# A change to a kernel

A Trainium2 kernel in raw Bass. Each change is traced through the code before it is run; then its result is given, and at the end why.

## The inputs

From the reference program:

~~~python
kernel_name = 'mk_hybrid_d1_jaxref_r4_1fb269'
~~~

The reference program's inputs, by name, type and shape:

~~~text
L0_attn_a_x: float32 [2, 2048, 256]
L0_attn_a_WQ: float32 [256, 256]
L0_attn_a_bQ: float32 [256]
L0_attn_a_WK: float32 [256, 256]
L0_attn_a_bK: float32 [256]
L0_attn_a_WV: float32 [256, 256]
L0_attn_a_bV: float32 [256]
L0_attn_a_WO: float32 [256, 256]
L0_attn_a_bO: float32 [256]
L0_attn_a_WQr: float32 [16, 16]
L0_attn_a_WKr: float32 [16, 16]
L0_attn_b_A_log: float32 [256, 16]
L0_attn_b_D_param: float32 [256]
L0_attn_b_W_bc: float32 [256, 32]
L0_attn_b_W_dt: float32 [256, 64]
L0_attn_b_W_dtproj: float32 [64, 256]
L0_attn_b_b_dtproj: float32 [256]
L0_ffn_router_w: float32 [64, 256]
L0_ffn_w_gate: float32 [64, 256, 192]
L0_ffn_w_up: float32 [64, 256, 192]
L0_ffn_w_down: float32 [64, 192, 256]
L0_ffn_ws_gate_up: float32 [256, 384]
L0_ffn_ws_down: float32 [192, 256]
~~~

## The kernel

This version passes the check below. Parts that the changes do not touch are left out, as marked.

~~~python
from contextlib import ExitStack
import numpy as np
import concourse.bass as bass
from concourse import mybir
F32 = mybir.dt.float32
BF16 = mybir.dt.bfloat16
I32 = mybir.dt.int32
U32 = mybir.dt.uint32
ALU = mybir.AluOpType
ACT = mybir.ActivationFunctionType
AX = mybir.AxisListType
P = 128
BATCH, SEQ, D = 2, 2048, 256
TOK = BATCH * SEQ
TILES = TOK // P
DC = D // P
HEADS, DK = 16, 16
GT = 4
GROUP = GT * P
GROUPS = TOK // GROUP
KT = SEQ // P
QC = SEQ // GROUP
LN_EPS = 1e-5
BANK = 512
EXPERTS, TOP, CAP, FF = 64, 8, 128, 192
FC, FP = 2, 96
# ... lines 27 to 37 stand in the diff
        self.sems = []
        ctx.callback(self.clear)
    def sb(self, name, shape, dt=F32):
        return self.ctx.enter_context(self.nc.sbuf_tensor(f"{self.tag}_{name}", shape, dt))
    def ps(self, name, shape, dt=F32):
        return self.ctx.enter_context(self.nc.psum_tensor(f"{self.tag}_{name}", shape, dt))
    def sem(self, name):
        self.sems.append(self.nc.alloc_semaphore(f"{self.tag}_{name}"))
# ... lines 46 to 59 left out
    def __init__(self, eng, turn, a=1, b=0, held=None):
        self.eng, self.turn, self.a, self.b = eng, turn, a, b
# ... lines 62 to 73 left out
def v(x):
    return x.value() if isinstance(x, Step) else x
def early(n, k):
    return isinstance(n, int) and n < k
def turns(eng, body, count, ring, first, last):
    assert (last - first) % ring == 0 and first >= 1
    for n in range(first):
        body(n, n % ring, n // ring, count - 1 - n)
    with eng.Fori(0, (last - first) // ring) as i:
        at = Step(eng, i)
        for n in range(first, first + ring):
            body(at * ring + n, n % ring, at + n // ring, count - last)
    for n in range(last, count):
        body(n, n % ring, n // ring, count - 1 - n)
def tile_of(x_sb, t):
    return x_sb[:, bass.ds(t, 1), :].rearrange("p a d -> p (a d)")
# ... lines 90 to 95 left out
def layer_norm_stats(dve, own, rows, stats, mom, var_ready):
    for j, x in enumerate(rows):
# ... lines 98 to 111 left out
def phase_qkv(nc, io, x_sb, v_sb, ident, q_dram, k_dram, sums, table):
    with ExitStack() as ctx:
# ... lines 114 to 126 left out
        xnT = m.sb("xnT", [P, 2, DC, GROUP])
        full = m.sb("full", [P, 2, GROUP])
        rest = m.sb("rest", [P, 2, GROUP])
        parts = m.sb("parts", [P, 2, 4, 3, GROUP], BF16)
        zeros = m.sb("zeros", [P, ROW])
        pT = m.ps("pT", [P, DC, BANK])
        pQK = m.ps("pQK", [P, 4, BANK])
        pV = m.ps("pV", [P, 2, BANK])
        w_in = m.sem("w_in")
        x_in = m.sem("x_in")
        consts = m.sem("consts")
# ... lines 138 to 162 left out
        FIRST, LAST = 2, GROUPS - 2
        @block.sync
        def _(sp):
# ... lines 166 to 168 left out
            def group(n, s, turn, ahead):
                b, col = v(n) // QC, (v(n) % QC) * GROUP
                for j in range(4):
                    sp.wait_ge(parts_ready, v(n * 4 + (j + 1)))
                    side, c2 = (q_dram, k_dram)[j // 2], j % 2
                    dst = side.rearrange("a (b r) n -> r a b n", b=BATCH)
                    sp.dma_start(dst[c2 * P:(c2 + 1) * P, :, bass.ds(b, 1), bass.ds(col, GROUP)]
                                 .rearrange("r a b n -> r a (b n)"), parts[:, s, j, :, :]).then_inc(stored[s], 16)
            turns(sp, group, GROUPS, 2, FIRST, LAST)
# ... lines 178 to 180 left out
        def _(pool):
# ... lines 182 to 197 left out
            turns(pool, group, GROUPS, 2, FIRST, LAST)
        @block.scalar
        def _(act):
# ... lines 201 to 207 left out
            for s in "qk":
                for h in range(P // DK):
                    act.dma_start(wr[s][DK * h:DK * h + DK, DK * h:DK * h + DK], ranks[s]).then_inc(blocks, 16)
# ... lines 211 to 235 left out
            turns(act, group, GROUPS, 2, FIRST, LAST)
            act.wait_ge(cleared, 16 * (len(sums) + 1))
        @block.vector
        def _(dve):
            for n, s in enumerate("qk"):
# ... lines 241 to 252 left out
            def norm(n):
                own = Chain(dve, dve_own, n * OWN_LN)
                rows = [tile_of(x_sb, v(n * GT) + j) for j in range(GT)]
                layer_norm_stats(dve, own, rows, stats, mom, var_ready)
                assert own.n == OWN_LN
# ... lines 258 to 260 left out
                for j in range(GT):
                    dve.tensor_scalar(xn[:, j, :], rows[j], mom[:, 4, j:j + 1], rstd[:, j:j + 1],
                                      ALU.subtract, ALU.mult).then_inc(xn_ready, 1)
            def group(n, s, turn, ahead):
# ... lines 265 to 275 left out
                b = v(n) // QC
                for j in range(2):
                    dve.wait_ge(v_done, v(n * 2 + (j + 1)))
                    kt = (v(n) % QC) * GT + 2 * j
                    dst = v_sb[:, bass.ds(b, 1), :, bass.ds(kt, 2), :]
                    dve.tensor_tensor(dst.rearrange("p b h t d -> p (b h) t d"),
                                      pV[:, j, :].rearrange("p (t h d) -> p h t d", t=2, h=HEADS),
                                      bv[:, :].rearrange("p (h a d) -> p h a d", h=HEADS, a=1)
                                      .to_broadcast([P, HEADS, 2, DK]), ALU.add).then_inc(v_out, 1)
            OWN_LN = 10
            norm(0)
            turns(dve, group, GROUPS, 2, FIRST, LAST)
            dve.wait_ge(v_out, 2 * GROUPS)
        @block.tensor
        def _(pe):
            pe.wait_ge(consts, 5)
            pe.wait_ge(w_in, 96)
            pe.wait_ge(blocks, 16 * 2 * (P // DK))
            for n, s in enumerate("qk"):
# ... lines 295 to 319 left out
            def group(n, s, turn, ahead):
                pe.wait_ge(xnT_ready, v(n + 1))
                for j in range(4):
                    side, c2 = "qk"[j // 2], j % 2
                    if not early(n, 1):
                        pe.wait_ge(part0_ready, v(n * 4 + (j - 3)))
                    for c in range(DC):
                        t = pe.matmul(pQK[:, j, :], wf[side][:, c, c2 * P:(c2 + 1) * P], xnT[:, s, c, :],
# ... lines 328 to 337 left out
                                          w_sb["v"][:, c, :], start=(c == 0), stop=(c == DC - 1))
                    t.then_inc(v_done, 1)
            turn_group(0)
            turns(pe, group, GROUPS, 2, FIRST, LAST)
def phase_attention(nc, v_sb, a_sb, q_dram, k_dram):
    SLOTS = 3
    NH = BATCH * HEADS
    STEPS = QC * KT
# ... lines 346 to 358 stand in the diff
        mx = m.sb("mx", [P, KT])
        nm = m.sb("nm", [P, SHIFT_ROWS, KT], BF16)
        nmT = m.sb("nmT", [SHIFT_ROWS * KT, P], BF16)
        identb = m.sb("identb", [P, P], BF16)
        comb = m.sb("comb", [P, QC, DK + 1])
# ... lines 364 to 374 stand in the diff
        acc_clear = m.sem("acc_clear")
        v_in = m.sem("v_in")
        row_scored = m.sem("row_scored")
        maxed = m.sem("maxed")
        col_scored = m.sem("col_scored")
        expd = m.sem("expd")
        summed = m.sem("summed")
# ... lines 382 to 387 left out
        nmT_ready = m.sem("nmT_ready")
        inverted = m.sem("inverted")
        normed = m.sem("normed")
        block = ctx.enter_context(nc.Block())
        def heads(eng, head, first=FIRST, last=LAST):
            for n in range(first):
                head(n, n % SLOTS, n // SLOTS, NH - 1 - n)
            with eng.Fori(0, (last - first) // SLOTS) as i:
                at = Step(eng, i)
                for n in range(first, first + SLOTS):
                    head(SLOTS * at + n, n % SLOTS, at + n // SLOTS, SLOTS)
            for n in range(last, NH):
# ... lines 400 to 417 stand in the diff
                        sp.wait_ge(summed, v(GR * n - 1))
                    load(n + 2, (s + 2) % SLOTS)
                if ahead >= 1:
                    shift(n + 1, (s + 1) % SLOTS)
            load(0, 0)
            load(1, 1)
            shift(0, 0)
            heads(sp, head)
        @block.gpsimd
        def _(pool):
            make_identity(pool, identb[:, :], consts, 0)
            pool.memset(comb[:, :, :], 0.0).then_inc(consts, 1)
            for c in range(QC):
                pool.wait_ge(consts, 3 + c)
# ... lines 432 to 442 stand in the diff
            def head(n, s, turn, ahead):
                if ahead >= 2:
                    if not start(n):
                        pool.wait_ge(summed, v(GR * n))
                    fetch(n + 2, (s + 2) % SLOTS)
            fetch(0, 0)
            fetch(1, 1)
            heads(pool, head)
        @block.scalar
        def _(act):
# ... lines 453 to 456 left out
                act.activation(acc_sb[:, :], pA[:, :], ACT.Copy).then_inc(acc_out, 1)
            def head(n, s, turn, ahead):
                for g in range(GR):
                    if not (start(n) and g < 2):
                        act.wait_ge(summed, v(GR * n + g - 1))
                    for j in range(HALF):
                        k = HALF * g + j
# ... lines 464 to 470 stand in the diff
        @block.vector
        def _(dve):
            dve.memset(pA[:, :], 0.0).then_inc(acc_clear, 1)
            def maxima(n, s, steps):
                for k in steps:
                    dve.wait_ge(row_scored, v(STEPS * n + k + 1))
                    dve.tensor_reduce(mx4[s][:, k // QC, k % QC:k % QC + 1], pR[:, (s + k) % 3, :],
                                      AX.X, ALU.max).then_inc(maxed, 1)
            def negate(n, s):
                dve.wait_ge(maxed, v(STEPS * n + STEPS))
                dve.tensor_reduce(mx[:, :], mx4[s][:, :, :], AX.X, ALU.max).then_inc(mx_ready, 1)
                dve.wait_ge(mx_ready, v(n + 1))
                dve.wait_ge(nm_turned, v(n))
                dve.tensor_scalar(nm[:, 0, :], mx[:, :], -1.0, None, ALU.mult).then_inc(nm_hi, 1)
                dve.wait_ge(nm_hi, v(n + 1))
                dve.scalar_tensor_tensor(out=nm[:, 1, :], in0=mx[:, :], scalar=-1.0, in1=nm[:, 0, :],
                                         op0=ALU.mult, op1=ALU.subtract).then_inc(nm_ready, 1)
# ... lines 488 to 494 stand in the diff
                dve.reciprocal(rden[:, :, :], O[:, :, :, DK:DK + 1].rearrange("p t c a -> p c (t a)"))\
                   .then_inc(inverted, 1)
                dve.wait_ge(inverted, v(n + 1))
                dst = a_sb[:, :, :, :, :].rearrange("p b h t d -> p (b h) t d")[:, bass.ds(v(n), 1), :, :]
                dve.tensor_tensor(dst.rearrange("p n (c t) d -> p (n c) t d", c=QC),
                                  O[:, :, :, 0:DK].rearrange("p t c d -> p c t d"),
                                  rden[:, :, :].rearrange("p c (t a) -> p c t a", a=1).to_broadcast([P, QC, GT, DK]),
                                  ALU.mult).then_inc(normed, 1)
# ... lines 503 to 518 stand in the diff
            negate(0, 0)
            send(0, 0, 0, first=True)
            maxima(1, 1, range(LEAD))
            heads(dve, head)
            normalise(NH - 1)
# ... lines 524 to 547 stand in the diff
                    if g == 0:
                        pe.wait_ge(v_in, v(n + 1))
                        if not start(n):
                            pe.wait_ge(acc_out, v(n))
                for j in range(QC * half, QC * half + QC):
                    t, c = (HALF * g + j) // QC, j % QC
                    mm = pe.matmul(pA[32 * c:32 * c + DK + 1, :], vh[s][:, t, :],
                                   probs[:, (HALF * g + j) % (2 * HALF), :],
# ... lines 556 to 574 stand in the diff
                if g > 0:
                    values(n, s, g - 1, half)
                elif not start(n):
# ... lines 578 to 606 stand in the diff
        wo = m.sb("wo", [P, DC, D])
        bo = m.sb("bo", [P, D])
        rows = m.sb("rows", [P, 2, GT, D])
        aT = m.sb("aT", [P, 2, DC, GROUP])
        pT = m.ps("pT", [P, DC, BANK])
        pO = m.ps("pO", [P, 2, BANK])
        w_in = m.sem("w_in")
        staged = m.sem("staged")
# ... lines 615 to 625 left out
        def _(pool):
            pool.wait_ge(w_in, 32)
            with pool.Fori(0, GROUPS) as g:
                rows_g = x_sb[:, bass.ds(g * GT, GT), :]
# ... lines 630 to 633 left out
        def _(act):
            def stage(n, s):
                if not early(n, 2):
                    act.wait_ge(turned, v(n - 1))
                src = a_sb[:, bass.ds(v(n) // QC, 1), :, bass.ds((v(n) % QC) * GT, GT), :]
                act.activation(rows[:, s, :, :].rearrange("p t (h d) -> p h t d", d=DK),
# ... lines 640 to 651 left out
        def _(dve):
            def group(n, s, turn, ahead):
                for j in range(2):
                    dve.wait_ge(made, v(n * 2 + (j + 1)))
                    dve.wait_ge(biased, v(n + 1))
                    pair = x_sb[:, bass.ds(v(n * GT) + 2 * j, 2), :]
                    dve.tensor_tensor(pair, pair, pO[:, j, :].rearrange("p (t d) -> p t d", t=2), ALU.add)\
# ... lines 659 to 662 left out
        def _(pe):
            pe.wait_ge(w_in, 32)
            def turn_group(n, s):
# ... lines 666 to 668 left out
                for c in range(DC):
                    for t in range(GT):
                        mm = pe.transpose(pT[:, c, t * P:(t + 1) * P], rows[:, s, t, c * P:(c + 1) * P], ident[:, :])
                mm.then_inc(turned, 1)
            def group(n, s, turn, ahead):
# ... lines 674 to 676 left out
                for j in range(2):
                    if not early(n, 1):
                        pe.wait_ge(added, v(n * 2 + (j - 1)))
                    for t in range(2):
                        for c in range(DC):
                            at = (2 * j + t) * P
                            mm = pe.matmul(pO[:, j, t * D:(t + 1) * D], aT[:, s, c, at:at + P], wo[:, c, :],
                                           start=(c == 0), stop=(c == DC - 1))
                    mm.then_inc(made, 1)
            turn_group(0, 0)
            turns(pe, group, GROUPS, 2, 2, GROUPS - 2)
def phase_route(nc, io, tag, x_sb, ident, table, order, xnT_all):
    G = 4
    N = TILES // G
    HT = TILES // 2
    with ExitStack() as ctx:
# ... lines 693 to 701 left out
        rows = m.sb("rows", [P, 2, G, ROW])
        xnT = m.sb("xnT", [P, DC, GROUP])
# ... lines 704 to 706 left out
        left = m.sb("left", [P, G, EXPERTS])
# ... lines 708 to 714 left out
        pT = m.ps("pT", [P, DC, BANK])
        pL = m.ps("pL", [P, 2, BANK])
        pV = m.ps("pV", [P, BANK])
        VT = pV[:, 0:2 * P]
        w_in = m.sem("w_in")
        consts = m.sem("consts")
# ... lines 721 to 740 left out
        FIRST, LAST = 2, N - 2
        @block.sync
        def _(sp):
            sp.dma_start(rw[:, :], io["router_w"]).then_inc(w_in, 16)
            dst = table[0:TOK, :].rearrange("(h t p) c -> p h t c", p=P, h=2)
            def group(n, s, turn, ahead):
                sp.wait_ge(weights, v(n + 1))
                for h in range(2):
                    sp.dma_start(dst[:, h, bass.ds(v(n * 2), 2), :], rows[:, s, 2 * h:2 * h + 2, :])\
                      .then_inc(stored[s], 16)
            turns(sp, group, N, 2, FIRST, LAST)
# ... lines 752 to 754 left out
        def _(pool):
# ... lines 756 to 760 left out
            turns(pool, group, N, 2, FIRST, LAST)
        @block.scalar
        def _(act):
            def copy_xnT(n):
# ... lines 765 to 768 left out
                act.activation(xnT_all[:, :, bass.ds(v(n * GROUP), GROUP)], pT[:, :, :], ACT.Copy).then_inc(kept, 1)
            def group(n, s, turn, ahead):
# ... lines 771 to 775 left out
                act.activation(ex[:, :, :], less[:, :, :], ACT.Exp).then_inc(exp_ready, 1)
            copy_xnT(0)
            turns(act, group, N, 2, FIRST, LAST)
            act.wait_ge(kept, N)
        @block.vector
        def _(dve):
# ... lines 782 to 790 left out
            def norm(n, s, turn):
# ... lines 792 to 794 left out
                for q in range(G):
                    dve.tensor_scalar(rows[:, s, q, 0:D], tile_of(x_sb, v(n * 2) + HT * (q // 2) + q % 2),
# ... lines 797 to 801 left out
            def group(n, s, turn, ahead):
# ... lines 803 to 821 left out
                for q in range(G):
                    own(dve.match_replace(left[:, q, :], top[:, q, :], lg[:, q, :], NEG))
                own.settle()
                own(dve.tensor_tensor(mask[:, :, :], left[:, :, :], lg[:, :, :], ALU.not_equal))
# ... lines 826 to 828 left out
                rk = rank[:, :].rearrange("p (h t) -> p h t", h=2)[:, :, bass.ds(v(n * 2), 2)]
# ... lines 830 to 841 left out
                assert own.n == OWN_ROUTE
                dve.tensor_tensor(rows[:, s, :, D:ROW], exm[:, :, :],
                                  rden[:, :].rearrange("p (g a) -> p g a", a=1).to_broadcast([P, G, EXPERTS]),
                                  ALU.mult).then_inc(weights, 1)
            def keep_order(n):
                dve.wait_ge(val_turned, v(n + 1))
                dve.tensor_copy(order[:, bass.ds(v(n * 256), 256)], VT).then_inc(val_out, 1)
            moments(0)
            norm(0, 0, 0)
            turns(dve, group, N, 2, FIRST, LAST)
# ... lines 852 to 855 left out
        def _(pe):
            pe.wait_ge(w_in, 16)
            for c in range(DC):
                mm = pe.transpose(pT[:, c, 0:EXPERTS], rw[:, c * P:(c + 1) * P], ident[0:EXPERTS, 0:EXPERTS])
            mm.then_inc(rw_turned, 1)
            pe.wait_ge(rwT_ready, 1)
            def turn_group(n, s):
# ... lines 863 to 865 left out
                for c in range(DC):
                    for q in range(G):
                        mm = pe.transpose(pT[:, c, q * P:(q + 1) * P], rows[:, s, q, c * P:(c + 1) * P], ident[:, :])
                mm.then_inc(turned, 1)
            def logits_of(n, s):
# ... lines 871 to 873 left out
                for q in range(G):
                    for c in range(DC):
                        mm = pe.matmul(pL[:, s, q * EXPERTS:(q + 1) * EXPERTS], xnT[:, c, q * P:(q + 1) * P],
                                       rwT[:, c, :], start=(c == 0), stop=(c == DC - 1))
                mm.then_inc(logits, 1)
            def group(n, s, turn, ahead):
# ... lines 880 to 885 left out
                for j in range(2):
                    mm = pe.transpose(VT[:, j * P:(j + 1) * P], val[:, j, :, :].rearrange("p h e -> p (h e)"),
                                      ident[:, :])
                mm.then_inc(val_turned, 1)
            turn_group(0, 0)
            logits_of(0, 0)
            turns(pe, group, N, 2, FIRST, LAST)
def phase_experts(nc, io, tag, x_sb, ident, order, xnT_all, table, sums):
    R = 6
    LEAD = 4
    HALF = 16 * R // 2
    G = 4
    N = TILES // G
    HT = TILES // 2
    with ExitStack() as ctx:
        m = Mem(nc, ctx, tag)
        firsts = m.sb("firsts", [P, CAP])
        both = m.sb("both", [EXPERTS, 2 * CAP])
# ... lines 904 to 911 left out
        s_gu = m.sb("s_gu", [FP, 2, 2 * FC, GROUP])
        s_hh = m.sb("s_hh", [FP, 2, FC, GROUP])
# ... lines 914 to 925 left out
        pX = m.ps("pX", [P, 2, BANK])
        pG = m.ps("pG", [P, 2, BANK])
        pY = m.ps("pY", [P, 2, BANK])
        pI = m.ps("pI", [P, BANK])
# ... lines 930 to 943 left out
        consts = m.sem("consts")
# ... lines 945 to 956 left out
        FIRST = R + 1
        LAST = FIRST + (EXPERTS - FIRST - LEAD) // R * R
        @block.sync
        def _(sp):
            sp.dma_start(s_wgu[:, :, :], io["ws_gate_up"].rearrange("(c p) n -> p c n", p=P)).then_inc(s_w_in, 16)
            sp.dma_start(s_wd[:, :, :], io["ws_down"].rearrange("(c p) n -> p c n", p=FP)).then_inc(s_w_in, 16)
            def expert(n, s, turn, ahead):
                if isinstance(n, int) and n == R:
# ... lines 965 to 968 left out
                for name, tile in (("w_gate", wg), ("w_up", wu)):
                    sp.dma_start(tile[:, s, :, :], io[name][bass.ds(v(n), 1), :, :]
                                 .rearrange("e (p c) f -> p (e c) f", c=DC)).then_inc(w_in[s], 16)
                sp.dma_start(wd[:, s, :, :], io["w_down"][bass.ds(v(n), 1), :, :]
                             .rearrange("e (p c) f -> p (e c) f", c=FC)).then_inc(w_in[s], 16)
            turns(sp, expert, EXPERTS, R, FIRST, LAST)
        @block.gpsimd
        def _(pool):
# ... lines 977 to 979 left out
            def shared_add(n):
                for h in range(2):
                    pool.wait_ge(s_y_ready, v(n * 2 + (h + 1)))
                    rows = x_sb[:, bass.ds(v(n * 2) + HT * h, 2), :]
                    pool.tensor_tensor(rows, rows, s_y[:, h, :].rearrange("p (t d) -> p t d", t=2), ALU.add)\
# ... lines 985 to 999 left out
            def gather(n, s, turn):
                pool.tensor_tensor(idx[s][:, :], ids[:, bass.ds(v(n), 1)], zero[:, :], ALU.add).then_inc(idx_ready, 1)
# ... lines 1002 to 1005 left out
                pool.indirect_dma_start(out=xg[s][:, :], out_offset=None, in_=table[:, :],
                                        in_offset=bass.IndirectOffsetOnAxis(ap=idx[s][:, 0:1], axis=0))\
                    .then_inc(x_in[s], 16)
            def expert(n, s, turn, ahead):
                if not early(n, 2):
                    pool.wait_ge(summed[s % 2], v(turn * HALF + 16 * (s // 2)))
                if ahead >= LEAD:
                    gather(n + LEAD, (s + LEAD) % R, turn + (s + LEAD) // R)
# ... lines 1014 to 1017 left out
                pool.indirect_dma_start(out=sums[s % 2][:, :],
                                        out_offset=bass.IndirectOffsetOnAxis(ap=idx[s][:, 0:1], axis=0),
# ... lines 1020 to 1060 left out
        def _(dve):
# ... lines 1062 to 1082 left out
            def weigh(n, s, turn):
                dve.wait_ge(down, v(n + 1))
                if not early(n, R):
                    dve.wait_ge(summed[s % 2], v(turn * HALF + (16 * (s // 2 + 1) - HALF)))
# ... lines 1087 to 1099 left out
        def _(pe):
            pe.wait_ge(s_w_in, 32)
            def shared_down(n, s, h):
# ... lines 1103 to 1105 left out
                for q in range(2):
                    for c in range(FC):
                        at = (2 * h + q) * P
                        mm = pe.matmul(pY[:, h, q * D:(q + 1) * D], s_hh[:, s, c, at:at + P], s_wd[:, c, :],
                                       start=(c == 0), stop=(c == FC - 1))
                mm.then_inc(s_down, 1)
            def shared(n, s, turn, ahead):
                for f in range(2 * FC):
                    if not early(n, 1):
                        pe.wait_ge(s_out, v(n * 4 + (f - 3)))
                    for c in range(DC):
                        mm = pe.matmul(s_bank[f], s_wgu[:, c, f * FP:(f + 1) * FP],
                                       xnT_all[:, c, bass.ds(v(n * GROUP), GROUP)],
                                       start=(c == 0), stop=(c == DC - 1))
                    mm.then_inc(s_gated, 1)
# ... lines 1121 to 1129 left out
            def turn_x(n, s, turn):
# ... lines 1131 to 1134 left out
                for c in range(DC):
                    mm = pe.transpose(pX[:, s % 2, c * P:(c + 1) * P], cols[:, c, :], ident[:, :])
                mm.then_inc(turned, 1)
            def down_product(n, s):
# ... lines 1139 to 1141 left out
                for c in range(FC):
                    mm = pe.matmul(pY[:, s % 2, 0:D], hh[:, s % 2, c * P:(c + 1) * P], wd[:, s, c, :],
                                   start=(c == 0), stop=(c == FC - 1))
                mm.then_inc(down, 1)
            def expert(n, s, turn, ahead):
# ... lines 1147 to 1152 left out
                for k, w in enumerate((wg, wu)):
                    cols = w[:, s, :, :].rearrange("p c (f k) -> p c k f", k=FC)
                    for f in range(FC):
                        for c in range(DC):
                            at = (FC * k + f) * P
                            mm = pe.matmul(pG[0:FP, s % 2, at:at + P], cols[:, c, f, :],
                                           xT[:, s % 2, c * P:(c + 1) * P], start=(c == 0), stop=(c == DC - 1))
                mm.then_inc(gated, 1)
# ... lines 1161 to 1165 left out
def phase_merge(nc, tag, x_sb, sums, out):
    with ExitStack() as ctx:
        m = Mem(nc, ctx, tag)
        part = m.sb("part", [P, 2, 2, GT, D])
# ... lines 1170 to 1173 left out
        FIRST, LAST = 2, GROUPS - 2
# ... lines 1175 to 1177 left out
        def _(sp):
            def load(n, s):
                if not early(n, 2):
                    sp.wait_ge(added, v((n - 1) * 2))
                for q in range(2):
                    src = sums[q][0:TOK, :].rearrange("(t p) d -> p t d", p=P)
                    sp.dma_start(part[:, s, q, :, :], group_of(src, n)).then_inc(s_in[s], 16)
# ... lines 1185 to 1194 left out
        def _(dve):
            def group(n, s, turn, ahead):
                dve.wait_ge(s_in[s], v(turn * 32 + 32))
                for q in range(2):
# ... lines 1199 to 1201 left out
                    dve.tensor_tensor(row, row, part[:, s, q, :, :], ALU.add).then_inc(added, 1)
# ... lines 1203 to 1213 left out
STATES, DT_RANK = 16, 64
BC = 2 * STATES
def phase_ssm_in(nc, io, tag, x_sb, sums, ident, xnT, delta, du, bc3, negA, dcol, sel, bc_dram):
    with ExitStack() as ctx:
# ... lines 1218 to 1223 left out
        part = m.sb("part", [P, 2, 2, GT, D])
# ... lines 1225 to 1249 left out
        consts = m.sem("consts")
# ... lines 1251 to 1273 left out
        FIRST, LAST = 2, GROUPS - 2
        def cols(a, n):
            at = bass.ds(v(n * GROUP), GROUP)
            return a[:, :, at] if len(a.shape) == 3 else a[:, at]
        @block.sync
        def _(sp):
            def load(n, s):
                if not early(n, 2):
                    sp.wait_ge(merged, v(n * 2 - 2))
                for q in range(2):
                    src = sums[q][0:TOK, :].rearrange("(t p) d -> p t d", p=P)
                    sp.dma_start(part[:, s, q, :, :], src[:, bass.ds(v(n * GT), GT), :]).then_inc(s_in[s], 16)
# ... lines 1286 to 1295 left out
            def group(n, s, turn, ahead):
# ... lines 1297 to 1299 left out
                sp.dma_start(bc_dram[:, bass.ds(v(n * GROUP), GROUP)], bc_row[:, s, :]).then_inc(row_stored[s], 16)
# ... lines 1301 to 1304 left out
        def _(pool):
            pool.memset(mhalf[:, :], -0.5).then_inc(consts, 1)
            pool.memset(sel[:, :, :], 0.0).then_inc(consts, 1)
# ... lines 1308 to 1312 left out
            def merge(n, s, turn):
                pool.wait_ge(s_in[s], v(turn * 32 + 32))
                rows = x_sb[:, bass.ds(v(n * GT), GT), :]
                for q in range(2):
                    if q:
                        pool.wait_ge(merged, v(n * 2 + 1))
                    pool.tensor_tensor(rows, rows, part[:, s, q, :, :], ALU.add).then_inc(merged, 1)
# ... lines 1320 to 1337 left out
        def _(act):
            act.wait_ge(w_in, 16 * 8)
            act.activation(alog[:, :, :], alog[:, :, :], ACT.Exp).then_inc(a_ready, 1)
# ... lines 1341 to 1343 left out
            def group(n, s, turn, ahead):
# ... lines 1345 to 1366 left out
                act.activation(e[:, :, :], size[:, :, :], ACT.Exp, scale=-1.0).then_inc(e_ready, 1)
# ... lines 1368 to 1430 left out
        def _(pe):
            pe.wait_ge(w_in, 16 * 8)
            def turn_group(n):
# ... lines 1434 to 1436 left out
                for c in range(DC):
                    for q in range(GT):
                        mm = pe.transpose(pT[:, c, q * P:(q + 1) * P], xn[:, q, c * P:(c + 1) * P], ident[:, :])
                mm.then_inc(turned, 1)
            def group(n, s, turn, ahead):
# ... lines 1442 to 1444 left out
                for c in range(DC):
                    mm = pe.matmul(pL[0:DT_RANK, :], wdt[:, c, :], cols(xnT, n)[:, c, :],
                                   start=(c == 0), stop=(c == DC - 1))
                mm.then_inc(projected, 1)
                if not early(n, 1):
                    pe.wait_ge(bc_ready, v(n * 2))
                for c in range(DC):
                    mm = pe.matmul(pB[0:3 * BC, :], wbc[:, c, :], cols(xnT, n)[:, c, :],
                                   start=(c == 0), stop=(c == DC - 1))
                mm.then_inc(projected, 1)
# ... lines 1455 to 1457 left out
                for c in range(DC):
                    mm = pe.matmul(pD[:, c, :], wdp[:, c * P:(c + 1) * P], low[:, :], start=True, stop=True)
                mm.then_inc(dt_done, 1)
# ... lines 1461 to 1464 left out
def phase_scan(nc, tag, ident, xnT, delta, du, bc3, negA, dcol, sel, bc_dram):
    SPAN = GROUP
    SPANS = SEQ // SPAN
    STEPS = SPANS * STATES
# ... lines 1469 to 1472 left out
    with ExitStack() as ctx:
# ... lines 1474 to 1483 left out
        consts = m.sem("consts")
# ... lines 1485 to 1505 left out
        def at(b, k):
# ... lines 1507 to 1530 left out
        def _(pool):
            for i, sem in enumerate(from_one):
# ... lines 1533 to 1548 left out
            def outputs(b, k):
# ... lines 1550 to 1552 left out
                before = hc_before(k)
                pool.wait_ge(summed, b * STEPS + ((0 if before is None else before + 1) + 1))
# ... lines 1555 to 1587 left out
        def _(dve):
# ... lines 1589 to 1600 left out
            def outputs(b, k):
# ... lines 1602 to 1604 left out
                before = hc_before(k)
                dve.wait_ge(summed, b * STEPS + ((0 if before is None else before + 1) + 1))
# ... lines 1607 to 1624 left out
        def _(pe):
# ... lines 1626 to 1631 left out
            def total(b, k):
# ... lines 1633 to 1639 left out
                for c in range(DC):
                    mm = pe.matmul(pY[:, c, :], ident[:, :], hc[hc_slot(k)][:, c, :],
                                   start=(n == 0), stop=(n == STATES - 1))
                mm.then_inc(summed, 1)
# ... lines 1644 to 1651 left out
def phase_ssm_out(nc, tag, x_sb, yT, ident):
    with ExitStack() as ctx:
# ... lines 1654 to 1662 left out
        def _(act):
            def pair(n, s, turn, ahead):
                if not early(n, 2):
                    act.wait_ge(turned, v(n - 1))
                act.activation(y[:, s, :, :], yT[:, :, bass.ds(v(n * 2 * P), 2 * P)], ACT.Copy).then_inc(staged, 1)
            turns(act, pair, PAIRS, 2, 2, PAIRS - 2)
        @block.vector
        def _(dve):
            def pair(n, s, turn, ahead):
                dve.wait_ge(turned, v(n + 1))
                rows = x_sb[:, bass.ds(v(n * 2), 2), :]
# ... lines 1674 to 1678 left out
        def _(pe):
            def pair(n, s, turn, ahead):
# ... lines 1681 to 1683 left out
                for t in range(2):
                    for c in range(DC):
                        mm = pe.transpose(pY[:, s, t * D + c * P:t * D + (c + 1) * P],
                                          y[:, s, c, t * P:(t + 1) * P], ident[:, :])
                mm.then_inc(turned, 1)
            turns(pe, pair, PAIRS, 2, 2, PAIRS - 2)
def state_space(nc, io, x_sb, sums, ident):
    with ExitStack() as ctx:
# ... lines 1692 to 1698 left out
        sel = m.sb("sel", [3 * BC, BC, P], BF16)
# ... lines 1700 to 1704 left out
    q_dram = nc.dram_tensor("query_parts", [3, BATCH * D, SEQ], BF16, kind="Internal").ap()
    k_dram = nc.dram_tensor("key_parts", [3, BATCH * D, SEQ], BF16, kind="Internal").ap()
    table = nc.dram_tensor("token_table", [TOK + P, ROW], F32, kind="Internal").ap()
    sums = [nc.dram_tensor(f"expert_sum{i}", [TOK + P, D], F32, kind="Internal").ap() for i in range(4)]
# ... lines 1709 to 1742 left out
~~~

## The check

Each version is built for the chip and then run in the instruction-level simulator with its race detector on. The run must end, and the outputs must be finite and agree with the reference within bounds. A version can fail by a data race, a semaphore race, a deadlock, NaN or inf, wrong values, a read of memory that it has not written, or a refusal by the build. The simulator fills memory that was never written with NaN and refuses most reads of bytes that still belong to an earlier tile.

## Change 1, to the kernel above

~~~diff
--- before.py
+++ after.py
@@ -27,11 +27,14 @@
 ROW = D + EXPERTS
 NEG = -3.0e38
 SPARE = TOK
-Q_PARTS = (0, 1, 2, 0, 1, 0)
-K_PARTS = (0, 0, 0, 1, 1, 2)
+Q_PARTS = (0, 1, 0, 1, 2, 0)
+K_PARTS = (0, 0, 1, 1, 0, 2)
+MAX_PARTS = 4
+MAX_ROWS = DK * MAX_PARTS
 PAIR_ROWS = DK * len(Q_PARTS)
 SHIFT_ROWS = 2
 ROWS = PAIR_ROWS + SHIFT_ROWS
+REST_ROWS = ROWS - MAX_ROWS
 class Mem:
     def __init__(self, nc, ctx, tag):
         self.nc, self.ctx, self.tag = nc, ctx, tag
@@ -346,13 +349,20 @@
     HALF = 8
     GR = STEPS // HALF
     LEAD = KT
-    LOADS = 2 * len(Q_PARTS)
+    LOADS = 2 * 2 * len(Q_PARTS)
+    SHIFTS = 2 * SHIFT_ROWS
+    RING = 4
+    SIDE = STEPS - HALF
+    LEFT_OUT = (16, 32, 44)
+    PLACES = STEPS + 1 + len(LEFT_OUT)
     FIRST, LAST = 1, NH - 4
-    assert (LAST - FIRST) % SLOTS == 0 and STEPS % SLOTS == 1
+    assert (LAST - FIRST) % SLOTS == 0 and STEPS % SLOTS == 1 and PLACES % RING == 0
     with ExitStack() as ctx:
         m = Mem(nc, ctx, "att")
         qs = [m.sb(f"qs{s}", [ROWS, SEQ], BF16) for s in range(SLOTS)]
         ks = [m.sb(f"ks{s}", [ROWS, SEQ], BF16) for s in range(SLOTS)]
+        q2 = [m.sb(f"q2{s}", [P, SEQ], BF16) for s in range(SLOTS)]
+        k2 = [m.sb(f"k2{s}", [P, SEQ], BF16) for s in range(SLOTS)]
         vh = [m.sb(f"vh{s}", [P, KT, DK + 1]) for s in range(SLOTS)]
         probs = m.sb("probs", [P, 2 * HALF, GROUP])
         mx4 = [m.sb(f"mx4{s}", [P, KT, QC]) for s in range(SLOTS)]
@@ -364,11 +374,8 @@
         acc_sb = m.sb("acc_sb", [P, GROUP])
         rden = m.sb("rden", [P, QC, GT])
         pR = m.ps("pR", [P, 3, BANK])
-        pS = m.ps("pS", [P, 3, BANK])
+        pS = m.ps("pS", [P, RING, BANK])
         pA = m.ps("pA", [P, BANK])
-        pO = m.ps("pO", [P, BANK])
-        O = pO[:, 0:KT * (DK + 1)].rearrange("p (t c d) -> p t c d", c=QC, d=DK + 1)
-        NT = pO[0:SHIFT_ROWS * KT, 384:384 + P]
         qk_in = [m.sem(f"qk_in{s}") for s in range(SLOTS)]
         shift_in = [m.sem(f"shift_in{s}") for s in range(SLOTS)]
         consts = m.sem("consts")
@@ -400,18 +407,30 @@
                 head(n, n % SLOTS, n // SLOTS, NH - 1 - n)
         def start(n):
             return isinstance(n, int) and n == 0
+        def place(k):
+            return k + sum(k >= left for left in LEFT_OUT) + (k >= SIDE)
+        SIDE_PLACE = place(SIDE) - 1
+        STEP_AT = {place(k): k for k in range(STEPS)}
+        def bank(at):
+            return pS[:, at % RING, :]
+        O = bank(SIDE_PLACE)[:, 0:KT * (DK + 1)].rearrange("p (t c d) -> p t c d", c=QC, d=DK + 1)
+        NT = bank(SIDE_PLACE)[0:SHIFT_ROWS * KT, 384:384 + P]
         @block.sync
         def _(sp):
             def load(n, s):
-                for side, tile, sel in ((q_dram, qs[s], Q_PARTS), (k_dram, ks[s], K_PARTS)):
+                for side, tile, twin, sel in ((q_dram, qs[s], q2[s], Q_PARTS), (k_dram, ks[s], k2[s], K_PARTS)):
                     for r, part in enumerate(sel):
                         sp.dma_start(tile[DK * r:DK * r + DK, :],
                                      side[part, bass.ds(v(n * DK), DK), :]).then_inc(qk_in[s], 16)
+                        at = (DK * r + MAX_ROWS) % P
+                        sp.dma_start(twin[at:at + DK, :],
+                                     side[part, bass.ds(v(n * DK), DK), :]).then_inc(qk_in[s], 16)
             def shift(n, s):
                 sp.wait_ge(nmT_ready, v(n + 1))
-                for r in range(SHIFT_ROWS):
-                    sp.dma_start(qs[s][PAIR_ROWS + r:PAIR_ROWS + r + 1, :].rearrange("a (t n) -> a t n", t=KT),
-                                 nmT[KT * r:KT * r + KT, :]).then_inc(shift_in[s], 16)
+                for tile, rows in ((qs[s], PAIR_ROWS), (q2[s], PAIR_ROWS - MAX_ROWS)):
+                    for r in range(SHIFT_ROWS):
+                        sp.dma_start(tile[rows + r:rows + r + 1, :].rearrange("a (t n) -> a t n", t=KT),
+                                     nmT[KT * r:KT * r + KT, :]).then_inc(shift_in[s], 16)
             def head(n, s, turn, ahead):
                 if ahead >= 2:
                     if not start(n):
@@ -432,11 +451,13 @@
                 pool.affine_select(out=comb[:, c, :], in_=comb[:, c, :], compare_op=ALU.not_equal, fill=1.0,
                                    base=-32 * c, pattern=[[-1, DK + 1]], channel_multiplier=1).then_inc(consts, 1)
             for s in range(SLOTS):
-                pool.wait_ge(consts, 7 + 2 * s)
+                pool.wait_ge(consts, 7 + 3 * s)
                 pool.memset(ks[s][PAIR_ROWS:ROWS, :], 1.0).then_inc(consts, 1)
-                pool.wait_ge(consts, 8 + 2 * s)
+                pool.wait_ge(consts, 8 + 3 * s)
+                pool.memset(k2[s][PAIR_ROWS - MAX_ROWS:REST_ROWS, :], 1.0).then_inc(consts, 1)
+                pool.wait_ge(consts, 9 + 3 * s)
                 pool.memset(vh[s][:, :, DK:DK + 1], 1.0).then_inc(consts, 1)
-            pool.wait_ge(consts, 7 + 2 * SLOTS)
+            pool.wait_ge(consts, 7 + 3 * SLOTS)
             def fetch(n, s):
                 src = v_sb[:, :, :, :, :].rearrange("p b h t d -> p (b h) t d")[:, bass.ds(v(n), 1), :, :]
                 pool.tensor_copy(vh[s][:, :, 0:DK], src.rearrange("p n t d -> p (n t) d")).then_inc(v_in, 1)
@@ -464,7 +485,7 @@
                         if j == 1 and g == 1 and not start(n):
                             drain(n - 1)
                         act.wait_ge(col_scored, v(STEPS * n + k + 1))
-                        act.activation(probs[:, k % (2 * HALF), :], pS[:, (s + k) % 3, :], ACT.Exp,
+                        act.activation(probs[:, k % (2 * HALF), :], bank(place(k)), ACT.Exp,
                                        scale=float(DK) ** -0.5).then_inc(expd, 1)
             heads(act, head)
             drain(NH - 1)
@@ -488,7 +509,7 @@
             def send(n, s, turn_before, first=False):
                 dve.wait_ge(nm_turned, v(n + 1))
                 if not first:
-                    dve.wait_ge(shift_in[(s + 2) % SLOTS], v(16 * SHIFT_ROWS * (turn_before + 1)))
+                    dve.wait_ge(shift_in[(s + 2) % SLOTS], v(16 * SHIFTS * (turn_before + 1)))
                 dve.tensor_copy(nmT[:, :], NT).then_inc(nmT_ready, 1)
             def normalise(n):
                 dve.wait_ge(combined, v(n + 1))
@@ -503,16 +524,14 @@
             def head(n, s, turn, ahead):
                 s1, s2 = (s + 1) % SLOTS, (s + 2) % SLOTS
                 if ahead >= 1:
-                    maxima(n + 1, s1, range(LEAD, 2 * LEAD))
-                if not start(n):
-                    normalise(n - 1)
-                if ahead >= 1:
-                    maxima(n + 1, s1, range(2 * LEAD, STEPS))
+                    maxima(n + 1, s1, range(LEAD, STEPS))
                     negate(n + 1, s1)
                 if ahead >= 2:
                     maxima(n + 2, s2, range(LEAD // 2))
                 if ahead >= 1:
                     send(n + 1, s1, turn)
+                if not start(n):
+                    normalise(n - 1)
                 if ahead >= 2:
                     maxima(n + 2, s2, range(LEAD // 2, LEAD))
             maxima(0, 0, range(STEPS))
@@ -524,24 +543,47 @@
             dve.wait_ge(normed, NH)
         @block.tensor
         def _(pe):
-            pe.wait_ge(consts, 2 + 1 + 4 + 2 * SLOTS)
+            pe.wait_ge(consts, 2 + 1 + 4 + 3 * SLOTS)
             pe.wait_ge(acc_clear, 1)
-            def row_score(n, s, turn, k, first=False):
+            def free_row(n, s, turn, k, first=False):
                 if k == 0:
                     pe.wait_ge(qk_in[s], v(16 * LOADS * (turn + 1)))
                 if not first:
                     pe.wait_ge(maxed, v(STEPS * n + k - 2))
+            def row_score(n, s, k):
+                q, kk = ((qs[s], ks[s]), (q2[s], k2[s]))[k % 2]
+                rows = (slice(0, MAX_ROWS), slice(MAX_ROWS, 2 * MAX_ROWS))[k % 2]
                 t, c = k // QC, k % QC
-                pe.matmul(pR[:, (s + k) % 3, :], qs[s][0:PAIR_ROWS, t * P:(t + 1) * P],
-                          ks[s][0:PAIR_ROWS, c * GROUP:(c + 1) * GROUP], start=True, stop=True).then_inc(row_scored, 1)
-            def col_score(n, s, turn, k):
+                pe.matmul(pR[:, (s + k) % 3, :], q[rows, t * P:(t + 1) * P],
+                          kk[rows, c * GROUP:(c + 1) * GROUP], start=True, stop=True).then_inc(row_scored, 1)
+            def free_bank(n, at):
+                before, n_before = at - RING, n
+                if before < 0:
+                    if start(n):
+                        return
+                    before, n_before = before + PLACES, n - 1
+                if before == SIDE_PLACE:
+                    if not start(n_before):
+                        pe.wait_ge(normed, v(n_before))
+                    if not (isinstance(n_before, int) and n_before == NH - 1):
+                        pe.wait_ge(nmT_ready, v(n_before + 2))
+                elif before in STEP_AT:
+                    pe.wait_ge(expd, v(STEPS * n_before + STEP_AT[before] + 1))
+                else:
+                    free_bank(n_before, before)
+            def free_col(n, s, turn, k):
                 if k == 0:
-                    pe.wait_ge(shift_in[s], v(16 * SHIFT_ROWS * (turn + 1)))
-                if not (start(n) and k < 3):
-                    pe.wait_ge(expd, v(STEPS * n + k - 2))
+                    pe.wait_ge(shift_in[s], v(16 * SHIFTS * (turn + 1)))
+                free_bank(n, place(k))
+            def col_half(n, s, k, half):
                 c, t = k % QC, k // QC
-                pe.matmul(pS[:, (s + k) % 3, :], ks[s][:, t * P:(t + 1) * P],
-                          qs[s][:, c * GROUP:(c + 1) * GROUP], start=True, stop=True).then_inc(col_scored, 1)
+                q, kk = ((qs[s], ks[s]), (q2[s], k2[s]))[(k + half) % 2]
+                at = MAX_ROWS * (k % 2)
+                rows = slice(at, at + (MAX_ROWS, REST_ROWS)[half])
+                mm = pe.matmul(bank(place(k)), kk[rows, t * P:(t + 1) * P],
+                               q[rows, c * GROUP:(c + 1) * GROUP], start=not half, stop=bool(half))
+                if half:
+                    mm.then_inc(col_scored, 1)
             def values(n, s, g, half):
                 if half == 0:
                     pe.wait_ge(expd, v(STEPS * n + HALF * (g + 1)))
@@ -556,19 +598,14 @@
                                    start=(t == 0), stop=(t == KT - 1), skip_group_check=True)
                 if half:
                     mm.then_inc(summed, 1)
-            def combine(n, last=False):
+            def combine(n):
                 pe.wait_ge(acc_out, v(n + 1))
-                if not start(n):
-                    pe.wait_ge(normed, v(n))
-                if not last:
-                    pe.wait_ge(nmT_ready, v(n + 2))
                 for t in range(GT):
                     mm = pe.matmul(O[:, t, :, :].rearrange("p c d -> p (c d)"), acc_sb[:, t * P:(t + 1) * P],
                                    comb[:, :, :].rearrange("p c d -> p (c d)"), start=True, stop=True)
                 mm.then_inc(combined, 1)
-            def turn_maxima(n, first=False):
+            def turn_maxima(n):
                 pe.wait_ge(nm_ready, v(n + 1))
-                pe.wait_ge(nmT_ready, v(n))
                 pe.matmul(NT, nm[:, :, :].rearrange("p r t -> p (r t)"), identb[:, :],
                           start=True, stop=True).then_inc(nm_turned, 1)
             def last_values(n, s, g, half):
@@ -578,29 +615,41 @@
                     values(n - 1, (s + 2) % SLOTS, GR - 1, half)
             def head(n, s, turn, ahead):
                 for g in range(GR):
-                    for j in range(HALF):
+                    for j in range(0, HALF, 2):
                         k = HALF * g + j
-                        col_score(n, s, turn, k)
+                        if k == SIDE:
+                            free_bank(n, SIDE_PLACE)
+                            if not start(n):
+                                combine(n - 1)
+                            if ahead >= 1:
+                                turn_maxima(n + 1)
                         over = (k + LEAD) // STEPS
-                        if ahead >= 1 + over:
-                            s_ahead = (s + 1 + over) % SLOTS
-                            row_score(n + 1 + over, s_ahead, turn + (s + 1 + over) // SLOTS, (k + LEAD) % STEPS)
-                        if j == 3:
-                            last_values(n, s, g, 0)
-                    if g == 1 and not start(n):
-                        combine(n - 1)
-                    last_values(n, s, g, 1)
-                    if g == 6 and ahead >= 1:
-                        turn_maxima(n + 1)
+                        rows = ahead >= 1 + over
+                        n_r, s_r, k_r = n + 1 + over, (s + 1 + over) % SLOTS, (k + LEAD) % STEPS
+                        turn_r = turn + (s + 1 + over) // SLOTS
+                        free_col(n, s, turn, k)
+                        free_col(n, s, turn, k + 1)
+                        for half in range(2):
+                            col_half(n, s, k, half)
+                            col_half(n, s, k + 1, half)
+                        if rows:
+                            for at in range(2):
+                                free_row(n_r, s_r, turn_r, k_r + at)
+                                row_score(n_r, s_r, k_r + at)
+                        if j % QC == 2:
+                            last_values(n, s, g, j // QC)
             for k in range(STEPS):
-                row_score(0, 0, 0, k, first=(k < 3))
+                free_row(0, 0, 0, k, first=(k < 3))
+                row_score(0, 0, k)
             turn_maxima(0)
             for k in range(LEAD):
-                row_score(1, 1, 0, k)
+                free_row(1, 1, 0, k)
+                row_score(1, 1, k)
             heads(pe, head)
             for half in range(2):
                 values(NH - 1, (NH - 1) % SLOTS, GR - 1, half)
-            combine(NH - 1, last=True)
+            pe.wait_ge(normed, NH - 1)
+            combine(NH - 1)
 def phase_attention_out(nc, io, x_sb, a_sb, ident):
     with ExitStack() as ctx:
         m = Mem(nc, ctx, "wo")
~~~

### Trace

1. Hunks in order.
 - Constants: `Q_PARTS`/`K_PARTS` reordered; `MAX_ROWS` = 64, `PAIR_ROWS` = 96, `ROWS` = 98, `REST_ROWS` = 34.
 - Attention constants and buffers: `LOADS` 24, `SHIFTS` 4, `RING` 4, `PLACES` 68; new `q2`, `k2`; `pS` has 4 banks; `pO` removed.
 - Helpers `place`, `bank`; `O` and `NT` move into a `pS` bank.
 - sync: twin loads and twin shift rows.
 - gpsimd: a ones memset on `k2`, `consts` recounted.
 - scalar: reads `bank(place(k))`.
 - vector: `SHIFTS` in `send`; `normalise` moved behind `send`.
 - tensor: halved column products, 64-row maxima products, `free_bank`, `combine` and `turn_maxima` at `SIDE`, and a new epilogue.

2. Numbers. STEPS = 4·16 = 64 and SIDE = 56. `place`: 15→15, 16→17, 31→32, 32→34, 43→45, 44→47, 55→58, 56→60, 63→67. `SIDE_PLACE` = 59, and unused places are 16, 33, 46. 68 % 4 = 0, so the ring carries across heads. Every skip is at an even k, so a pair k, k+1 has adjacent places and two different banks. Banks: `pR` 3 + `pS` 4 + `pA` 1 = 8, as before.

3. Operand rows. A load puts r = 0..5 at twin rows 64, 80, 96, 112, 0, 16; shifts go to twin rows 32 and 33. Even k: half 0 takes `qs` rows 0–63, half 1 `q2` rows 0–33. Odd k: half 0 takes `q2` rows 64–127, half 1 `qs` rows 64–97. Each sum covers six pairs plus two shift rows. Are rows unwritten? Twin rows 34–63 are, but no slice reaches them. `k2` rows 32–33 come from `memset(k2[s][PAIR_ROWS - MAX_ROWS:REST_ROWS, :], 1.0)`. Operand starts 0 and 64 are row tile positions that the Trainium skill's TensorE page allows.

4. Values. The pair set is the same six combinations in another order. Row maxima now use only (0,0), (1,0), (0,1), (1,1). The result is only a softmax shift; the same shift enters numerator and denominator, and the omitted terms are tiny. It cancels.

5. Counts. `consts`: 2 + 1 + 4 = 7, then three per slot under waits 7+3s, 8+3s, 9+3s, ending at 16; the tensor engine waits for 2+1+4+9 = 16. `qk_in`: 2 sides × 6 parts × 2 tiles = 24 = `LOADS`. `shift_in`: 2 tiles × 2 rows = 4 = `SHIFTS`, used in both `send` and `free_col`. All agree.

6. Slot reuse of `q2`/`k2`. `load(n+2)` waits for `summed` 8n−1, which is values group 6 of head n−1, half 1. That is issued at g = 7, j = 6, after the column halves of k = 62, 63. The Trainium skill's TensorE page says matmuls start and finish in program order, so all slot readers are finished. Shift rows of head n+1 wait for `nmT_ready` n+2, which follows `turn_maxima(n+1)` in head n, long after head n−2's readers. The maxima products read twin rows 64–127 or `qs` rows 0–63, never shift rows.

7. Ring reuse. Place 4 looks at 0, waiting for `expd` of step 0. Place 20 looks at 16, absent, then recurses to 12. Place 37 goes through 33 to 29; place 50 through 46 to 42. Place 0 of head n+1 looks at −4 + 68 = 64, step 60 of head n; place 3 gives 67, step 63. Head 0 returns early at places 0–3. Is bank 3 still holding head 0's `NT`, from `turn_maxima(0)`? `free_col` at k = 0 waits for `shift_in[0]`, whose DMA follows `nmT_ready` 1, which the `NT` copy posts. Closed.

8. Side bank (59 % 4 = 3). At k = 56, `free_bank(n, 59)` waits for place 55, step 52: `expd` 64n+53. Then `combine(n-1)` and `turn_maxima(n+1)` write it. Could the vector engine read `O` while `NT` is written, a same-bank collision? `send(n+1)` now stands before `normalise(n-1)` and waits for `nm_turned` n+2, so both products are complete before either read. Next use of bank 3 is place 63, step 59, in pair k = 58: it waits for `normed` n and `nmT_ready` n+2. Both readers are then through. `O` takes columns 0–271 and `NT` 384–511, each product opening and closing its own group.

9. Removed waits. `combine` lost `normed` and `nmT_ready`, and `turn_maxima` lost `nmT_ready`. Place 63 of the preceding head already waited for them; head 0 has step 7. In the last head, `normed` is still waited for and the send that does not exist is skipped by `n_before == NH - 1`. The last `combine` waits for `normed` NH−1; the last `values` waited for `expd` 64·NH, which frees step 63's bank.

10. Deadlock question. In head n, pairs k = 48..54 have issued rows 0–7 of head n+2 before k = 56. The vector engine needs exactly these before `send`: maxima(n+1, 16..63), `negate`, maxima(n+2, 0..7). The tensor engine's `nm_ready` n+2 needs `negate(n+1)`, whose last row product was at k = 46. So it arrives. At k = 58, k_r = 10 needs `maxed` through step 7 and k_r = 11 through step 8. Step 8 comes after `send` and `normalise`, whose inputs were issued at k = 56. No cycle. Heads NH−2 and NH−1 drop rows through `ahead`; head NH−1 still normalises NH−2.

11. Scalar engine. Group g needs `summed` 8n+g−1, values g−2, issued by j = 6 of group g−1. Values 0 at g = 1, j = 2 waits for `acc_out` n. The drain before exp of k = 9 needs last values of head n−1, issued at g = 0, j = 6. `free_col` for k = 11 needs only exp 7 (place 11−4). It proceeds. The drain's own waits are left out, but `combine(n-2)` precedes these last values, so `acc_sb` is not overwritten early.

12. Row tiles. The Trainium skill's PSUM page warns that two row tiles must not write one bank together. Column halves k and k+1 sit in different banks, and both halves of one k use the same row tile. `pR` places k and k+1 differ modulo 3; reuse at k+3 waits for `maxed`. Half 0 has `start`, half 1 `stop`, and the interleaved groups occupy separate banks.

13. Space. `q2` and `k2` add 6 × 4096 B = 24 KiB. Visible attention buffers come to about 87 KiB, and three token-sized tensors of 32 KiB each bring roughly 183 KiB of 208. The outer allocations are partly left out, so this is not fully formed.

14. Weighing. The riskiest new access is the vector read of `O` in a bank shared with `NT` and with column scores. It is closed by `send` before `normalise` and by the `normed`/`nmT_ready` waits in `free_bank`. No printed line yields a fault; the unseen outer space is the remaining risk. The forecast is a pass.

Verdict before the run: it passes the check (chance of passing: 87 in 100).

### Result

The version passed the check. It also gave the right result on a Trainium2 chip.

## Why change 1 passed

A near version failed with a data race:

~~~text
PsumBankConflict: PSUM bank conflict (core 0): PE WRITE(att_pS) and the earlier PE WRITE(att_pS) both use PSUM bank 3, partitions 0-31, and nothing orders them: the earlier instruction is PE instruction #294 and engine PE is only synchronized with PE instructions through #291. PSUM collision: two Tensor Engine matmuls from different row tiles (stationary operands at SBUF partitions 0 and 64, tiling mode 64x128) write the same PSUM bank quadrant (partitions 0-127 and 0-127) without ordering. The PE array runs different row tiles of one tiling mode concurrently; on trn2 this is NRT error 1004 (PSUM_COLLISION) at 4 or more fp32 columns per matmul and silently wrong sums at 1-2 columns.
[cut]
~~~

From that version to this one (the hunks that bear on the fault; 7 others are left out):

~~~diff
--- before.py
+++ after.py
@@ -421,13 +423,13 @@
                         sp.dma_start(tile[DK * r:DK * r + DK, :],
                                      side[part, bass.ds(v(n * DK), DK), :]).then_inc(qk_in[s], 16)
-                    for r, part in enumerate(sel[:MAX_PARTS]):
-                        at = MAX_ROWS + DK * r
+                        at = (DK * r + MAX_ROWS) % P
                         sp.dma_start(twin[at:at + DK, :],
                                      side[part, bass.ds(v(n * DK), DK), :]).then_inc(qk_in[s], 16)
             def shift(n, s):
                 sp.wait_ge(nmT_ready, v(n + 1))
-                for r in range(SHIFT_ROWS):
-                    sp.dma_start(qs[s][PAIR_ROWS + r:PAIR_ROWS + r + 1, :].rearrange("a (t n) -> a t n", t=KT),
-                                 nmT[KT * r:KT * r + KT, :]).then_inc(shift_in[s], 16)
+                for tile, rows in ((qs[s], PAIR_ROWS), (q2[s], PAIR_ROWS - MAX_ROWS)):
+                    for r in range(SHIFT_ROWS):
+                        sp.dma_start(tile[rows + r:rows + r + 1, :].rearrange("a (t n) -> a t n", t=KT),
+                                     nmT[KT * r:KT * r + KT, :]).then_inc(shift_in[s], 16)
             def head(n, s, turn, ahead):
                 if ahead >= 2:
@@ -570,11 +574,13 @@
             def free_col(n, s, turn, k):
                 if k == 0:
-                    pe.wait_ge(shift_in[s], v(16 * SHIFT_ROWS * (turn + 1)))
+                    pe.wait_ge(shift_in[s], v(16 * SHIFTS * (turn + 1)))
                 free_bank(n, place(k))
             def col_half(n, s, k, half):
                 c, t = k % QC, k // QC
-                rows = (slice(0, MAX_ROWS), slice(MAX_ROWS, ROWS))[half]
-                mm = pe.matmul(bank(place(k)), ks[s][rows, t * P:(t + 1) * P],
-                               qs[s][rows, c * GROUP:(c + 1) * GROUP], start=not half, stop=bool(half))
+                q, kk = ((qs[s], ks[s]), (q2[s], k2[s]))[(k + half) % 2]
+                at = MAX_ROWS * (k % 2)
+                rows = slice(at, at + (MAX_ROWS, REST_ROWS)[half])
+                mm = pe.matmul(bank(place(k)), kk[rows, t * P:(t + 1) * P],
+                               q[rows, c * GROUP:(c + 1) * GROUP], start=not half, stop=bool(half))
                 if half:
                     mm.then_inc(col_scored, 1)
~~~

The place most likely to break is the split column product, where two matmuls accumulate into one `pS` bank. The near version took `rows = (slice(0, MAX_ROWS), slice(MAX_ROWS, ROWS))[half]` from `ks[s]`/`qs[s]`. Half 0 therefore sat on row tile 0 and half 1 on row tile 64, both writing `bank(place(k))` with no wait between them that covers half 0. The message reports just that: stationary operands at partitions 0 and 64, mode 64x128, bank 3. It does not name the steps; the two halves of one `k` are the likely pair.

The deciding rule stands in the message and in the Trainium skill's PSUM page, which agree: different row tiles of one tiling mode may not write one bank quadrant at once, and software must order them.

This version sets `at = MAX_ROWS * (k % 2)`, so both halves of a step share one row tile. The twin load `at = (DK * r + MAX_ROWS) % P` puts parts 4 and 5 at twin rows 0–31 to make that possible. The row tiles that run side by side, `k` and `k + 1`, use neighbouring banks.

A bank may later change row tile: place 13 is step 13 (tile 64) and place 17 is step 16 (tile 0), both bank 1. There `free_bank` waits for `expd` of the old step. For `pR`, `free_row` waits for `maxed`. The chip run agrees.

The trace in hindsight. The forecast was right. Step 12 decided it: "both halves of one k use the same row tile", with k and k+1 in different banks; step 7's waits cover a bank that changes row tile, and step 12's `maxed` wait covers `pR`. Step 14 named the shared `O`/`NT` bank as riskiest, while the near version failed at the row tiles. Step 13 rested on outer allocations that are left out, and step 11 on the unseen waits of `drain`. The simulator and chip runs settle the space doubt and show that the run ends with right values; no run isolates the `send`-before-`normalise` order.

To carry over. When a matmul is split along its contraction into accumulating halves of one tiling mode, check that both halves start in the same row tile, or that a wait or an explicit drain orders them, since the halves write one PSUM bank.
